# Ordering of the scalar engine's expert-weight copies into the down-projection slots of the MoE half

A Trainium2 kernel in raw Bass, reviewed for correctness before it was run.

## The reference

~~~python
import numpy as np
import jax
import jax.numpy as jnp
def _softmax(x, axis=-1):
    return jax.nn.softmax(x, axis=axis)
def _gelu(x):
    return jax.nn.gelu(x, approximate=True)
def _silu(x):
    return jax.nn.silu(x)
def _sigmoid(x):
    return jax.nn.sigmoid(x)
def _layernorm(x, axis=-1, eps=1e-05):
    m = jnp.mean(x, axis=axis, keepdims=True)
    v = jnp.var(x, axis=axis, keepdims=True)
    return (x - m) / jnp.sqrt(v + eps)
def _scatter_add(tgt, idx, src, axis=0):
    return tgt.at[idx].add(src)
def _segment_sum(src, seg, n):
    return jax.ops.segment_sum(src, seg, n)
kernel_name = 'mk_decoder_preln_d1_seqx_r4_61b5e3'
def setup_inputs(seed: int=0):
    np.random.seed(seed)
    _w = jnp.asarray
    def _rec_inputs():
        import jax
        import jax.numpy as jnp
        _rk = jax.random.key(seed)
        x = 7.22e-05 + 1 * jax.random.normal(jax.random.fold_in(_rk, 1), (16, 256, 256), jnp.float32)
        _lenS = 256 - jax.random.randint(jax.random.fold_in(_rk, 7), (16,), 0, max(1, 256 // 4) + 1, jnp.int32)
        _lenS2 = 256 - jax.random.randint(jax.random.fold_in(_rk, 8), (16,), 0, max(1, 256 // 4) + 1, jnp.int32)
        _ctx_1024P = jax.random.normal(jax.random.fold_in(_rk, 11), (16, 16, 256), jnp.float32)
        _ctx_1024c = jax.random.dirichlet(jax.random.fold_in(_rk, 511), 0.3 * jnp.ones((16,), jnp.float32), (16, 256))
        _ctx_1024t = jnp.einsum('bsk,bkd->bsd', _ctx_1024c, _ctx_1024P)
        _ctx_1024t = _ctx_1024t * jax.lax.rsqrt(jnp.mean(jnp.square(_ctx_1024t)) + 1e-12) * 0.953939
        ctx_1024 = 4.13588e-05 + 0.999923 * (_ctx_1024t + 0.3 * jax.random.normal(jax.random.fold_in(_rk, 611), (16, 256, 256), jnp.float32))
        return (x, ctx_1024)
    x, ctx_1024 = _rec_inputs()
    def _L0_attn_setup():
        import jax, jax.numpy as jnp
        import numpy as np
        B, S, D = (4, 1024, 256)
        key = jax.random.key(seed)
        ks = jax.random.split(key, 7)
        scale = 1.0 / np.sqrt(D)
        return {'x': jax.random.normal(ks[0], (B, S, D), dtype=jnp.float32), 'Wk': jax.random.normal(ks[1], (D, D), dtype=jnp.float32) * scale, 'bk': jax.random.normal(ks[2], (D,), dtype=jnp.float32) * scale, 'Wv': jax.random.normal(ks[3], (D, D), dtype=jnp.float32) * scale, 'bv': jax.random.normal(ks[4], (D,), dtype=jnp.float32) * scale, 'Wq': jax.random.normal(ks[5], (D, D), dtype=jnp.float32) * scale, 'bq': jax.random.normal(ks[6], (D,), dtype=jnp.float32) * scale}
    _L0_attn_all = _L0_attn_setup()
    _L0_attn_in = {k: v for k, v in _L0_attn_all.items() if k in ('Wk', 'bk', 'Wv', 'bv', 'Wq', 'bq')}
    del _L0_attn_all
    def _L0_xattn_setup():
        import jax, jax.numpy as jnp
        import numpy as np
        import math
        NUM_HEADS = 16
        KEY_DIM = 64
        MODEL_DIM = 256
        NEG_INF = -1000000000.0
        def _get_slopes(n):
            def pow2_slopes(n):
                start = 2 ** (-2 ** (-(math.log2(n) - 3)))
                return [start * start ** i for i in range(n)]
            if math.log2(n).is_integer():
                s = pow2_slopes(n)
            else:
                c = 2 ** math.floor(math.log2(n))
                s = pow2_slopes(c) + pow2_slopes(2 * c)[0::2][:n - c]
            return jnp.asarray(s, dtype=jnp.float32)
        key = jax.random.key(seed)
        ks = jax.random.split(key, 11)
        B, S, D = (4, 512, MODEL_DIM)
        P = NUM_HEADS * KEY_DIM
        sd = 1.0 / math.sqrt(D)
        return {'query': jax.random.normal(ks[0], (B, S, D), jnp.float32), 'key': jax.random.normal(ks[1], (B, S, D), jnp.float32), 'value': jax.random.normal(ks[2], (B, S, D), jnp.float32), 'Wq': jax.random.normal(ks[3], (D, P), jnp.float32) * sd, 'bq': jnp.zeros((P,), jnp.float32), 'Wk': jax.random.normal(ks[4], (D, P), jnp.float32) * sd, 'bk': jnp.zeros((P,), jnp.float32), 'Wv': jax.random.normal(ks[5], (D, P), jnp.float32) * sd, 'bv': jnp.zeros((P,), jnp.float32), 'Wo': jax.random.normal(ks[6], (P, D), jnp.float32) * (1.0 / math.sqrt(P)), 'bo': jnp.zeros((D,), jnp.float32)}
    _L0_xattn_all = _L0_xattn_setup()
    _L0_xattn_in = {k: v for k, v in _L0_xattn_all.items() if k in ('Wq', 'bq', 'Wk', 'bk', 'Wv', 'bv', 'Wo', 'bo')}
    del _L0_xattn_all
    def _L0_ffn_setup():
        import jax, jax.numpy as jnp
        import numpy as np
        D_MODEL = 256
        D1, D2 = (32, 32)
        F1, F2 = (64, 64)
        E = 64
        TOP_K = 2
        def kmoe(x_flat, W_router, A, B, scale, bias, d_in1, d_in2, d_out1, d_out2, top_k):
            logits = x_flat @ W_router.T
            vals, idx = jax.lax.top_k(logits, top_k)
            probs = jax.nn.softmax(vals, axis=-1)
            xs = x_flat.reshape(-1, d_in1, d_in2)
            Ag = A[idx]
            Bg = B[idx]
            Y = jnp.einsum('nkoi,nij,nkpj->nkop', Ag, xs, Bg)
            out = jnp.einsum('nkop,nk->nop', Y, probs).reshape(-1, d_out1 * d_out2)
            return out * scale + bias
        key = jax.random.key(seed)
        ks = jax.random.split(key, 12)
        s = 0.02
        return {'x': jax.random.normal(ks[0], (4, 512, D_MODEL), dtype=jnp.float32), 'W_up': jax.random.normal(ks[1], (E, D1 * D2), dtype=jnp.float32) * s, 'A_up': jax.random.normal(ks[2], (E, F1, D1), dtype=jnp.float32) * s, 'B_up': jax.random.normal(ks[3], (E, F2, D2), dtype=jnp.float32) * s, 'scale_up': jnp.ones((1,), dtype=jnp.float32), 'bias_up': jnp.zeros((F1 * F2,), dtype=jnp.float32), 'W_down': jax.random.normal(ks[4], (E, F1 * F2), dtype=jnp.float32) * s, 'A_down': jax.random.normal(ks[5], (E, D1, F1), dtype=jnp.float32) * s, 'B_down': jax.random.normal(ks[6], (E, D2, F2), dtype=jnp.float32) * s, 'scale_down': jnp.ones((1,), dtype=jnp.float32), 'bias_down': jnp.zeros((D1 * D2,), dtype=jnp.float32)}
    _L0_ffn_all = _L0_ffn_setup()
    _L0_ffn_in = {k: v for k, v in _L0_ffn_all.items() if k in ('W_up', 'A_up', 'B_up', 'scale_up', 'bias_up', 'W_down', 'A_down', 'B_down', 'scale_down', 'bias_down')}
    del _L0_ffn_all
    return {'x': x, 'ctx_1024': ctx_1024, 'L0_attn_Wk': _L0_attn_in['Wk'], 'L0_attn_bk': _L0_attn_in['bk'], 'L0_attn_Wv': _L0_attn_in['Wv'], 'L0_attn_bv': _L0_attn_in['bv'], 'L0_attn_Wq': _L0_attn_in['Wq'], 'L0_attn_bq': _L0_attn_in['bq'], 'L0_xattn_Wq': _L0_xattn_in['Wq'], 'L0_xattn_bq': _L0_xattn_in['bq'], 'L0_xattn_Wk': _L0_xattn_in['Wk'], 'L0_xattn_bk': _L0_xattn_in['bk'], 'L0_xattn_Wv': _L0_xattn_in['Wv'], 'L0_xattn_bv': _L0_xattn_in['bv'], 'L0_xattn_Wo': _L0_xattn_in['Wo'], 'L0_xattn_bo': _L0_xattn_in['bo'], 'L0_ffn_W_up': _L0_ffn_in['W_up'], 'L0_ffn_A_up': _L0_ffn_in['A_up'], 'L0_ffn_B_up': _L0_ffn_in['B_up'], 'L0_ffn_scale_up': _L0_ffn_in['scale_up'], 'L0_ffn_bias_up': _L0_ffn_in['bias_up'], 'L0_ffn_W_down': _L0_ffn_in['W_down'], 'L0_ffn_A_down': _L0_ffn_in['A_down'], 'L0_ffn_B_down': _L0_ffn_in['B_down'], 'L0_ffn_scale_down': _L0_ffn_in['scale_down'], 'L0_ffn_bias_down': _L0_ffn_in['bias_down']}
def reference(x, ctx_1024, L0_attn_Wk, L0_attn_bk, L0_attn_Wv, L0_attn_bv, L0_attn_Wq, L0_attn_bq, L0_xattn_Wq, L0_xattn_bq, L0_xattn_Wk, L0_xattn_bk, L0_xattn_Wv, L0_xattn_bv, L0_xattn_Wo, L0_xattn_bo, L0_ffn_W_up, L0_ffn_A_up, L0_ffn_B_up, L0_ffn_scale_up, L0_ffn_bias_up, L0_ffn_W_down, L0_ffn_A_down, L0_ffn_B_down, L0_ffn_scale_down, L0_ffn_bias_down):
    import jax
    import jax.numpy as jnp
    def _L0_attn_ref(x, Wk, bk, Wv, bv, Wq, bq):
        import jax, jax.numpy as jnp
        import numpy as np
        B, S, D = (4, 1024, 256)
        k = jnp.fft.fft(x @ Wk.T + bk)
        v = jnp.fft.fft(x @ Wv.T + bv)
        q = jnp.fft.fft(x @ Wq.T + bq)
        inv_q = jnp.conj(q)
        kv = jnp.cumsum(k * v, axis=1)
        queried = kv * inv_q
        nrm = jnp.sqrt(jnp.sum(jnp.abs(queried) ** 2, axis=-1, keepdims=True))
        queried = queried / (1e-09 + nrm)
        d = x.shape[-1]
        return jnp.real(jnp.fft.ifft(queried)) / np.sqrt(d).astype(np.float32)
    def _L0_xattn_ref(query, key, value, Wq, bq, Wk, bk, Wv, bv, Wo, bo):
        import jax, jax.numpy as jnp
        import numpy as np
        import math
        NUM_HEADS = 16
        KEY_DIM = 64
        MODEL_DIM = 256
        NEG_INF = -1000000000.0
        def _get_slopes(n):
            def pow2_slopes(n):
                start = 2 ** (-2 ** (-(math.log2(n) - 3)))
                return [start * start ** i for i in range(n)]
            if math.log2(n).is_integer():
                s = pow2_slopes(n)
            else:
                c = 2 ** math.floor(math.log2(n))
                s = pow2_slopes(c) + pow2_slopes(2 * c)[0::2][:n - c]
            return jnp.asarray(s, dtype=jnp.float32)
        B, S, _ = query.shape
        H, Kd = (NUM_HEADS, KEY_DIM)
        def split_heads(x):
            return x.reshape(B, S, H, Kd).transpose(0, 2, 1, 3)
        q = split_heads(query @ Wq + bq)
        k = split_heads(key @ Wk + bk)
        v = split_heads(value @ Wv + bv)
        logits = jnp.einsum('bhqd,bhkd->bhqk', q, k) / jnp.sqrt(jnp.float32(Kd))
        i = jnp.arange(S)[:, None]
        j = jnp.arange(S)[None, :]
        causal = jnp.where(i >= j, 0.0, NEG_INF).astype(jnp.float32)
        rel = (i - j).astype(jnp.float32)
        slopes = _get_slopes(H)
        alibi = slopes[:, None, None] * rel
        logits = logits + causal[None, None, :, :] + alibi[None, :, :, :]
        weights = jax.nn.softmax(logits, axis=-1)
        attn = jnp.einsum('bhqk,bhkd->bhqd', weights, v)
        concat = attn.transpose(0, 2, 1, 3).reshape(B, S, H * Kd)
        return concat @ Wo + bo
    def _L0_ffn_ref(x, W_up, A_up, B_up, scale_up, bias_up, W_down, A_down, B_down, scale_down, bias_down):
        import jax, jax.numpy as jnp
        import numpy as np
        D_MODEL = 256
        D1, D2 = (32, 32)
        F1, F2 = (64, 64)
        E = 64
        TOP_K = 2
        def kmoe(x_flat, W_router, A, B, scale, bias, d_in1, d_in2, d_out1, d_out2, top_k):
            logits = x_flat @ W_router.T
            vals, idx = jax.lax.top_k(logits, top_k)
            probs = jax.nn.softmax(vals, axis=-1)
            xs = x_flat.reshape(-1, d_in1, d_in2)
            Ag = A[idx]
            Bg = B[idx]
            Y = jnp.einsum('nkoi,nij,nkpj->nkop', Ag, xs, Bg)
            out = jnp.einsum('nkop,nk->nop', Y, probs).reshape(-1, d_out1 * d_out2)
            return out * scale + bias
        orig_shape = x.shape
        x_flat = x.reshape(-1, D1 * D2)
        h = kmoe(x_flat, W_up, A_up, B_up, scale_up, bias_up, D1, D2, F1, F2, TOP_K)
        h = jax.nn.gelu(h, approximate=False)
        y = kmoe(h, W_down, A_down, B_down, scale_down, bias_down, F1, F2, D1, D2, TOP_K)
        return y.reshape(*orig_shape[:-1], D_MODEL)
    x = x + _L0_attn_ref(_layernorm(x, axis=-1), L0_attn_Wk, L0_attn_bk, L0_attn_Wv, L0_attn_bv, L0_attn_Wq, L0_attn_bq)
    x = x + _L0_xattn_ref(_layernorm(x, axis=-1), ctx_1024, ctx_1024, L0_xattn_Wq, L0_xattn_bq, L0_xattn_Wk, L0_xattn_bk, L0_xattn_Wv, L0_xattn_bv, L0_xattn_Wo, L0_xattn_bo)
    x = x + _L0_ffn_ref(_layernorm(x, axis=-1), L0_ffn_W_up, L0_ffn_A_up, L0_ffn_B_up, L0_ffn_scale_up, L0_ffn_bias_up, L0_ffn_W_down, L0_ffn_A_down, L0_ffn_B_down, L0_ffn_scale_down, L0_ffn_bias_down)
    return x
_drawn_inputs = setup_inputs
def setup_inputs(seed=0):
    import zlib
    import numpy as np
    out = dict(_drawn_inputs(seed))
    spreads = {'L0_xattn_bq': (0.0, 0.321),
     'L0_xattn_bk': (0.0, 0.8),
     'L0_xattn_bv': (0.0, 0.1),
     'L0_xattn_bo': (0.0, 0.1),
     'L0_ffn_bias_up': (0.0, 0.8),
     'L0_ffn_bias_down': (0.0, 0.1)}
    factors = {'L0_attn_Wk': 8.0,
     'L0_attn_bk': 8.0,
     'L0_attn_Wv': 8.0,
     'L0_attn_bv': 8.0,
     'L0_attn_Wq': 8.0,
     'L0_attn_bq': 8.0,
     'L0_ffn_W_up': 8.0,
     'L0_ffn_A_up': 8.0,
     'L0_ffn_B_up': 8.0,
     'L0_ffn_W_down': 8.0,
     'L0_ffn_A_down': 8.0,
     'L0_ffn_B_down': 8.0}
    for name, (base, spread) in spreads.items():
        noise = np.random.default_rng([zlib.crc32(name.encode()), seed]).standard_normal(out[name].shape)
        drawn = base * np.exp(spread * noise) if base else spread * noise
        out[name] = jnp.asarray(drawn.astype(out[name].dtype))
    for name, factor in factors.items():
        out[name] = (out[name] * factor).astype(out[name].dtype)
    return out
~~~

## The kernel before

This version failed with a data race:

~~~text
RaceCondition: Single-core race (core 0)
WRITE(chosen_dn0) without proper synchronization with prior op READ(chosen_dn0) which is PE instruction #7163, but this WRITE is only synchronized with PE instructions through #7157.
Prior Instruction I-5225 :  PE Matmult out=[dt.float32@FA_set+32896:[[512, 64], [1, 64]]] in=[dt.float32@chosen_dn0_set+49792:[[768, 64], [1, 64]], dt.float32@h_set+262401:[[4096, 64], [2, 64]]] start_tensor_calc=True stop_tensor_calc=True tile_size=(64, 64) tile_position=(64, 64) 
Current Instruction I-3556 : ACT TensorCopy out=[dt.float32@chosen_dn0_set+49440:[[768, 64], [352, 2], [1, 32]]] in=[dt.float32@experts_set:R[Activation_tmp_3561][[8192, 64], [1, 64]]] 
~~~

Parts that the change does not touch are left out, as marked.

~~~python
import math
from contextlib import ExitStack
import numpy as np
import concourse.bass as bass
from concourse import mybir
F32 = mybir.dt.float32
I32 = mybir.dt.int32
U32 = mybir.dt.uint32
ALU = mybir.AluOpType
ACT = mybir.ActivationFunctionType
P = 128
BATCH, SEQ, DIM = 16, 256, 256
RT = SEQ // P
CT = DIM // P
HEADS, KEY = 16, 64
PAIRS = HEADS // 2
EXPERTS, TOPK = 64, 2
TOKENS = SEQ * DIM // 1024
D1, F1 = 32, 64
UP_TOK = P // D1
UP_GROUPS = TOKENS // UP_TOK
DN_TOK = 8
DN_GROUPS = TOKENS // DN_TOK
UP_SLOTS, DN_SLOTS = 4, 3
GROUPS = UP_GROUPS + DN_GROUPS
CHOOSERS = {"pool": {"up": range(0, 1), "dn": range(0, 2)},
            "dve": {"up": range(1, 2), "dn": range(2, 5)},
            "act": {"up": range(2, 4), "dn": range(5, 8)}}
LOADED = 4
CHOOSE_PARTS = 2
LN_EPS = 1e-5
BIG = 1.0e9
TOP = 3.0e38
def at(b, per_batch, k):
    return b * per_batch + k
def hold(eng, passed, sem, value):
    eng.wait_ge(sem, value)
    eng.sem_inc(passed, 1)
def spread(ap, axis, n):
    wide = ap.unsqueeze(axis)
# ... lines 41 to 43 left out
def decoder_layer(nc, t, out):
    ctx = ExitStack()
    with ctx:
        def sb(name, shape, dt=F32):
            return ctx.enter_context(nc.sbuf_tensor(name, shape, dt))
        def sem(name):
            return ctx.enter_context(nc.semaphore(name))
# ... lines 51 to 105 left out
        A_UP, B_UP = TOPK * UP_TOK * F1, TOPK * F1
        A_DN, B_DN = DN_TOK * TOPK * D1, DN_TOK // 2 * TOPK * D1
        chosen_up = [sb(f"chosen_up{i}", [P, A_UP + B_UP]) for i in range(UP_SLOTS)]
        chosen_dn = [sb(f"chosen_dn{i}", [P, A_DN + B_DN]) for i in range(DN_SLOTS)]
        yT = sb("yT", [P, CT, SEQ])
        W = [sb(f"W{i}", [P, A_DN // 2]) for i in (0, 1)]
# ... lines 112 to 126 left out
        def bank(name):
            return ctx.enter_context(nc.psum_tensor(name, [P, 512], F32))
        TR, S0, S1, PT, O, FA, FB, G = (bank(n) for n in ("TR", "S0", "S1", "PT", "O", "FA", "FB", "G"))
        S, F, X = [S0, S1], [FA, FB], [O, TR]
# ... lines 131 to 157 left out
        route_spread, pm_ready, offsets_ready = sem("route_spread"), sem("pm_ready"), sem("offsets_ready")
        first_done, W_ready, second_done = sem("first_done"), sem("W_ready"), sem("second_done")
        hidden_in, h_ready, y_kept = sem("hidden_in"), sem("h_ready"), sem("y_kept")
        y_turned, out_ready = sem("y_turned"), sem("out_ready")
        result_free = sem("result_free")
        passed = sem("passed")
        FOURIER_LOADS = 6
        ATTN_LOADS = 10
        FFN_LOADS = 9
# ... lines 167 to 191 left out
        def choose_dn(copy, held, g, tokens):
            to = chosen_dn[g % DN_SLOTS]
            for n in tokens:
                u, half = n // 2, n % 2
# ... lines 196 to 207 left out
        ORDER = [("ln3_stats", None), ("ln1_stats", None), ("ln3", None), ("k_proj", None), ("ln3_turn", None),
# ... lines 209 to 229 left out
        FFN_STEPS = {"ln3_stats", "ln3", "ln3_turn", "x2_bias", "logits_up", "route_top_up", "route_up", "choose", "up",
# ... lines 231 to 253 left out
                sp.wait_ge(out_ready, at(c, 1, 1))
                sp.dma_start(out[c].rearrange("(t p) c -> p t c", p=P), xn3[:, :, :]).then_inc(out_stored, 16)
                sp.wait_ge(out_stored, at(c, 16, 16))
                sp.sem_inc(result_free, 1)
            load(0)
            sp.sem_inc(result_free, 1)
            sp.dma_start(idft[:, :, :], t["idft"].rearrange("(j p) c -> p j c", p=P)).then_inc(attn_tables, 16)
            sp.dma_start(bin_weight[:, :], t["bin_weight"]).then_inc(attn_tables, 16)
            for dst, name in ((wk, "xWk"), (wv, "xWv"), (wq, "xWq"), (wo, "xWo")):
                sp.dma_start(dst[:, :, :], t[name].rearrange("(j p) c -> p j c", p=P)).then_inc(attn_tables, 16)
            for dst, name in ((bq, "xbq"), (bk, "xbk"), (bv, "xbv")):
                sp.dma_start(dst[:, :], t[name]).then_inc(attn_tables, 16)
            sp.dma_start(bo_row, t["xbo"]).then_inc(attn_tables, 16)
            sp.dma_start(neg_bias[:, :, :], t["neg_bias"]).then_inc(ffn_tables, 16)
            for dst, name in ((r_up, "r_up"), (r_dn, "r_dn")):
                sp.dma_start(dst[:, :, :], t[name]).then_inc(ffn_tables, 16)
            for dst, name in ((experts_up, "experts_up"), (experts_dn, "experts_dn"), (bias_up[:, :], "bias_up"),
                              (bias_dn[:, :], "bias_dn")):
                sp.dma_start(dst, t[name]).then_inc(ffn_tables, 16)
            sp.dma_start(scale_up[:, :], t["scale_up"].to_broadcast([P, 1])).then_inc(ffn_tables, 16)
            sp.dma_start(scale_dn[:, :], t["scale_dn"].to_broadcast([P, 1])).then_inc(ffn_tables, 16)
            load(1)
            with sp.Fori(0, BATCH - 2) as c:
                load(c + 2)
                store(c)
            store(BATCH - 2)
            store(BATCH - 1)
        @block.gpsimd
        def _(pool):
            pool.memset(vals[:, :, :, KEY:KEY + 1], 1.0).then_inc(vals_ones, 1)
            pool.memset(ones[:, :], 1.0).then_inc(vals_ones, 1)
            pool.memset(root[:, :], 0.5).then_inc(exponents, 1)
            pool.memset(inv_root[:, :], -0.5).then_inc(exponents, 1)
            for buf in [own] + chosen_up + chosen_dn:
                pool.memset(buf[:, :], 0.0).then_inc(zeroed, 1)
            pool.wait_ge(exponents, 2)
            pool.wait_ge(ffn_tables, 16 * FFN_LOADS)
            def deviation(b, k):
                hold(pool, passed, ln_moments[k], at(b, 2, 2))
                pool.tensor_scalar(var_eps[:, k, :], moments[:, k, :, 1], LN_EPS, None, ALU.add).then_inc(ln_rstd[k], 1)
                pool.wait_ge(ln_rstd[k], at(b, 2, 1))
                pool.tensor_tensor(rstd[:, k, :], var_eps[:, k, :], inv_root[:, :], ALU.pow).then_inc(ln_rstd[k], 1)
            def fpower_root(b):
                pool.wait_ge(fpower_kept, at(b, 1, 1))
                pool.tensor_tensor(fnorm[:, :], fpower[:, :], root[:, :], ALU.pow).then_inc(fnorm_step, 1)
                hold(pool, passed, fnorm_step, at(b, 2, 1))
                pool.tensor_scalar(fnorm[:, :], fnorm[:, :], 1e-9, None, ALU.add).then_inc(fnorm_step, 1)
            def cross(b, k, left, left_sem, left_n, right):
                pool.wait_ge(left_sem, left_n)
                pool.wait_ge(proj_kept, at(b, 26, 12 + 2 * k))
                pool.tensor_tensor(prodB[:, 0:256], left[:, 0:256], right[:, 256:512], ALU.mult).then_inc(crossed, 1)
                pool.tensor_tensor(prodB[:, 256:512], left[:, 256:512], right[:, 0:256], ALU.mult).then_inc(crossed, 1)
                pool.wait_ge(straight, at(b, 2, k + 1))
                hold(pool, passed, crossed, at(b, 4, 2 * k + 2))
                to, zero = (0, 256) if k == 0 else (256, 0)
                pool.tensor_copy(prodB[0:1, to:to + 256], prodA[0:1, 256:512]).then_inc(lane_fixed, 1)
                pool.memset(prodB[0:1, zero:zero + 256], 0.0).then_inc(lane_fixed, 1)
                hold(pool, passed, lane_fixed, at(b, 6, 3 * k + 2))
                pool.memset(prodA[0:1, 256:512], 0.0).then_inc(lane_fixed, 1)
            def bias_x1(b):
                pool.wait_ge(ln_done[1], at(b, 2, 2))
                pool.wait_ge(bias_made, 1)
                pool.tensor_tensor(x1[:, :, :], x1[:, :, :], spread(out_bias[:, :], 1, RT), ALU.add).then_inc(x1_biased, 1)
            def bias_x2(c):
                pool.wait_ge(ln_done[2], at(c, 2, 2))
                pool.tensor_tensor(x2[:, :, :], x2[:, :, :], spread(bias_dn[:, :], 1, RT), ALU.add).then_inc(x2_biased, 1)
            held = {}
            def choose(c, n_part):
                n, part = n_part
                layer = "up" if n < UP_GROUPS else "dn"
                tokens = CHOOSERS["pool"][layer]
                if part == 0:
                    fetch_offsets(held, mybir.EngineType.Pool, n, tokens)
                if n < UP_GROUPS:
                    if n >= UP_SLOTS:
                        hold(pool, passed, second_done, at(c, GROUPS, n - UP_SLOTS + 1))
                    choose_up(pool.tensor_copy, held, n, tokens).then_inc(chosen_pool, 1)
                else:
                    g = n - UP_GROUPS
                    if g >= DN_SLOTS and part == 0:
                        hold(pool, passed, second_done, at(c, GROUPS, n - DN_SLOTS + 1))
                    cut = (len(tokens) + 1) // CHOOSE_PARTS
                    last = choose_dn(pool.tensor_copy, held, g, tokens[:cut] if part == 0 else tokens[cut:])
                    if part == CHOOSE_PARTS - 1:
                        last.then_inc(chosen_pool, 1)
            def route(c, layer):
                hold(pool, passed, offsets_ready, at(c, 2, layer + 1))
            steps = {"choose": choose, "route_up": lambda c: route(c, 0), "route_dn": lambda c: route(c, 1),
                     "ln1": lambda b: deviation(b, 0), "ln2": lambda b: deviation(b, 1), "ln3": lambda c: deviation(c, 2),
                     "product_kv": lambda b: cross(b, 0, kF, proj_kept, at(b, 26, 12), vF),
                     "product_q": lambda b: cross(b, 1, KV, summed, at(b, 2, 2), qF),
                     "fpower": fpower_root, "ln2_turn": bias_x1, "logits_up": bias_x2}
            both_halves(lambda b, c: go(steps, b, c), pool)
        @block.scalar
        def _(act):
            act.wait_ge(folded, 3)
            for i, s in enumerate((S0, S1, PT)):
                act.copy(wf[:, :, i, :], s[:, :].rearrange("p (j f) -> p j f", j=CT)).then_inc(folded_kept, 1)
            act.wait_ge(folded, 4)
            act.copy(bf[:, :, 0:3], TR[:, 0:8].rearrange("p (j i) -> p j i", j=2)[:, :, 0:3]).then_inc(folded_kept, 1)
            act.wait_ge(attn_tables, 16 * ATTN_LOADS)
            act.mul(bq_neg[:, :], bq[:, :], -1.0 / math.sqrt(KEY)).then_inc(folded_kept, 1)
            act.wait_ge(folded, 5)
            act.copy(out_bias[:, :], O[:, 0:DIM]).then_inc(bias_made, 1)
            act.wait_ge(folded_kept, 5)
            def k_proj(b):
                for r in range(4):
                    act.wait_ge(proj_done, at(b, 15, r + 1))
                    for i in range(2):
                        m = 2 * r + i
                        act.activation(kT[:, m, :], k_banks[r][:, i * 256:(i + 1) * 256], ACT.Identity,
                                       bias=bk[:, m:m + 1]).then_inc(proj_kept, 1)
            def keep_xnT(b, k):
                act.wait_ge(xn_turned, at(b, 2, k))
                act.copy(xnT[:, :, :], TR[:, :].rearrange("p (c s) -> p c s", c=CT)).then_inc(xnT_ready, 1)
            def f_proj(b):
                for i, (dst, s) in enumerate(((kF, S0), (vF, S1), (qF, PT))):
                    act.wait_ge(proj_done, at(b, 15, 5 + i))
                    for half in range(2):
                        act.activation(dst[:, half * 256:(half + 1) * 256], s[:, half * 256:(half + 1) * 256],
                                       ACT.Identity, bias=bf[:, half, i:i + 1]).then_inc(proj_kept, 1)
            def v_proj(b, r):
                if isinstance(b, int) and r == 0:
                    act.wait_ge(vals_ones, 2)
                act.wait_ge(proj_done, at(b, 15, 8 + r))
                act.copy(vals[:, r // 2, (r % 2) * 8:(r % 2) * 8 + 8, 0:KEY],
                         v_banks[r][:, :].rearrange("p (h d) -> p h d", d=KEY)).then_inc(proj_kept, 1)
            def inverse(b):
                act.wait_ge(Q_ready, at(b, 2, 2))
                act.activation(Qsq, Q, ACT.Square).then_inc(Qsq_ready, 1)
            def q_proj(b):
                for r in range(4):
                    act.wait_ge(proj_done, at(b, 15, 12 + r))
                    for i in range(2):
                        m = 2 * r + i
                        act.activation(qT[:, m, :], q_banks[r][:, i * 256:(i + 1) * 256], ACT.Identity,
                                       bias=bq_neg[:, m:m + 1], scale=-1.0 / math.sqrt(KEY)).then_inc(proj_kept, 1)
            def head(b, i):
                if i < HEADS:
                    act.wait_ge(scores_masked, at(b, 32, 2 * i + 2))
                    for rt, (lo, hi) in enumerate(((0, 128), (128, 384))):
                        act.activation(probs[i % 3][:, lo:hi], probs[i % 3][:, lo:hi], ACT.Exp,
                                       bias=neg_max[:, i % 3, rt:rt + 1], scale=-1.0).then_inc(probs_ready, 1)
                e = i - 2
                if 0 <= e < HEADS and e % 2 == 0:
                    act.wait_ge(probs_turned, at(b, 16, e + 1))
                    act.copy(probsT[e % 2], PT[:, 0:384]).then_inc(probsT_act, 1)
                if i >= 5 and i % 2 == 1:
                    m = (i - 5) // 2
                    act.wait_ge(pair_turned, at(b, 8, m + 1))
                    act.copy(qT[:, m, :], X[m % 2][:, 0:256]).then_inc(pair_kept, 1)
            def ln3(c):
                act.wait_ge(xn3_turned, at(c, 1, 1))
                act.copy(xn3T[:, :, :], FA[:, :].rearrange("p (c s) -> p c s", c=CT)).then_inc(xn3T_ready, 1)
                act.wait_ge(xn3T_ready, at(c, 1, 1))
                act.wait_ge(zeroed, 1 + UP_SLOTS + DN_SLOTS)
                for n in (0, 1):
                    for il in range(4):
                        act.copy(*own_parts(n, il)).then_inc(own_act, 1)
            def route_exp(c, layer):
                act.wait_ge(gap_ready, at(c, 2, layer + 1))
                act.activation(egap[:, :], gap[:, :], ACT.Exp).then_inc(gap_exp, 1)
            def route(c, layer):
                hold(act, passed, offsets_ready, at(c, 2, layer + 1))
            held = {}
            def choose(c, n_part):
                n, part = n_part
                layer = "up" if n < UP_GROUPS else "dn"
                tokens = CHOOSERS["act"][layer]
                if part == 0:
                    fetch_offsets(held, mybir.EngineType.Activation, n, tokens)
                if n < UP_GROUPS:
                    choose_up(act.copy, held, n, tokens).then_inc(chosen_act, 1)
                else:
                    g = n - UP_GROUPS
                    cut = (len(tokens) + 1) // CHOOSE_PARTS
                    last = choose_dn(act.copy, held, g, tokens[:cut] if part == 0 else tokens[cut:])
                    if part == CHOOSE_PARTS - 1:
                        last.then_inc(chosen_act, 1)
            def up(c, g):
                if g == 0:
                    return
                g -= 1
                act.wait_ge(hidden_in, at(c, 16, g + 1))
                cols = slice(g * UP_TOK * F1, (g + 1) * UP_TOK * F1)
                above = h[F1:P, cols].rearrange("p (n q two) -> p n q two", n=UP_TOK, two=2)[:, :, :, 0]
                odd = pre[g % 2].rearrange("p (n q two) -> p n q two", n=UP_TOK, two=2)[:, :, :, 1]
                act.activation(h[0:F1, cols], pre[g % 2], ACT.Gelu).then_inc(h_ready, 1)
                act.activation(above, odd, ACT.Gelu).then_inc(h_ready, 1)
                second = h[F1:P, cols].rearrange("p (u q two) -> p u q two", u=UP_TOK // 2, two=2)[:, :, :, 1]
                of = pre[g % 2].rearrange("p (u two q) -> p u two q", u=UP_TOK // 2, two=2)[:, :, 1, :]
                act.activation(second, of, ACT.Gelu).then_inc(h_ready, 1)
            steps = {"k_proj": k_proj, "ln1_turn": lambda b: keep_xnT(b, 1), "f_proj": f_proj, "v_proj": v_proj,
                     "inverse": inverse, "ln2_turn": lambda b: keep_xnT(b, 2), "q_proj": q_proj, "head": head,
                     "ln3_turn": ln3, "route_top_up": lambda c: route_exp(c, 0), "route_up": lambda c: route(c, 0),
                     "up": up, "route_top_dn": lambda c: route_exp(c, 1), "route_dn": lambda c: route(c, 1),
                     "choose": choose}
            both_halves(lambda b, c: go(steps, b, c), act)
        @block.tensor
        def _(pe):
            pe.wait_ge(fourier_tables, 16 * FOURIER_LOADS)
            for i, s in enumerate((S0, S1, PT)):
                for ct in range(CT):
                    for j in range(2):
                        mm = pe.matmul(s[:, ct * 256:(ct + 1) * 256], wnat[:, i, j, ct * P:(ct + 1) * P],
                                       dft[:, j, :], start=(j == 0), stop=(j == 1))
                mm.then_inc(folded, 1)
            for half in range(2):
                for j in range(2):
                    mm = pe.matmul(TR[:, 4 * half:4 * half + 3], dft[:, j, half * P:(half + 1) * P],
                                   bnat[:, j, :], start=(j == 0), stop=(j == 1))
            mm.then_inc(folded, 1)
            pe.wait_ge(attn_tables, 16 * ATTN_LOADS)
            pe.wait_ge(bv_spread, 1)
            pe.wait_ge(vals_ones, 2)
            for m in range(PAIRS):
                pe.matmul(O[:, 0:DIM], bv_wide[:, m, :], wo[:, m, :], start=(m == 0), stop=False)
            pe.matmul(O[:, 0:DIM], ones[0:1, :], bo_row, start=False, stop=True).then_inc(folded, 1)
            pe.wait_ge(folded_kept, 5)
            pe.wait_ge(bias_made, 1)
            def k_proj(b):
                pe.wait_ge(ctx_loaded, at(b, 16, 16))
                pe.wait_ge(scores_masked, at(b, 32, 0))
                pe.wait_ge(probsT_act, at(b, 8, 0))
                pe.wait_ge(probsT_dve, at(b, 8, 0))
                pe.wait_ge(x2_done, at(b, 1, 0))
                for r in range(4):
                    for i in range(2):
                        m = 2 * r + i
                        for ct in range(CT):
                            mm = pe.matmul(k_banks[r][:, i * 256:(i + 1) * 256], wk[:, ct, m * P:(m + 1) * P],
                                           ctxT[:, ct, :], start=(ct == 0), stop=(ct == CT - 1))
                    mm.then_inc(proj_done, 1)
            def turn(b, k):
                pe.wait_ge(ln_done[k - 1], at(b, 2, 2))
                if k == 1:
                    pe.wait_ge(pair_kept, at(b, 8, 0))
                else:
                    pe.wait_ge(x1_done, at(b, 2, 2))
                for ct in range(CT):
                    for rt in range(RT):
                        mm = pe.transpose(TR[:, ct * 256 + rt * P:ct * 256 + (rt + 1) * P],
                                          xn[:, rt, ct * P:(ct + 1) * P], ident[:, :])
                mm.then_inc(xn_turned, 1)
            def f_proj(b):
                pe.wait_ge(xnT_ready, at(b, 2, 1))
                for i, s in enumerate((S0, S1, PT)):
                    pe.wait_ge(proj_kept, at(b, 26, 2 * i + 2))
                    for half in range(2):
                        for ct in range(CT):
                            mm = pe.matmul(s[:, half * 256:(half + 1) * 256], wf[:, ct, i, half * P:(half + 1) * P],
                                           xnT[:, ct, :], start=(ct == 0), stop=(ct == CT - 1))
                    mm.then_inc(proj_done, 1)
            def v_proj(b, r):
                pe.wait_ge(proj_kept, at(b, 26, 10 + 2 * r if r < 3 else 8))
                for ct in range(CT):
                    mm = pe.matmul(v_banks[r][:, :], ctxT[:, ct, (r // 2) * P:(r // 2 + 1) * P],
                                   wv[:, ct, (r % 2) * 512:(r % 2 + 1) * 512], start=(ct == 0), stop=(ct == CT - 1))
                mm.then_inc(proj_done, 1)
            def inverse(b):
                pe.wait_ge(Q_ready, at(b, 2, 2))
                pe.wait_ge(proj_kept, at(b, 26, 18))
                for rt in range(RT):
                    for half in range(2):
                        pe.matmul(O[:, rt * 256:(rt + 1) * 256], Q[:, half * 256 + rt * P:half * 256 + (rt + 1) * P],
                                  idft[:, half, :], start=(half == 0), stop=(half == 1))
                pe.wait_ge(Qsq_ready, at(b, 1, 1))
                for rt in range(RT):
                    for half in range(2):
                        mm = pe.matmul(TR[:, rt:rt + 1], Qsq[:, half * 256 + rt * P:half * 256 + (rt + 1) * P],
                                       bin_weight[:, :], start=(half == 0), stop=(half == 1))
                mm.then_inc(inverse_done, 1)
            def q_proj(b):
                pe.wait_ge(xnT_ready, at(b, 2, 2))
                for r in range(4):
                    if r == 3:
                        pe.wait_ge(x1_done, at(b, 2, 2))
                    else:
                        pe.wait_ge(proj_kept, at(b, 26, 15 + r))
                    for i in range(2):
                        m = 2 * r + i
                        for ct in range(CT):
                            mm = pe.matmul(q_banks[r][:, i * 256:(i + 1) * 256], wq[:, ct, m * P:(m + 1) * P],
                                           xnT[:, ct, :], start=(ct == 0), stop=(ct == CT - 1))
                    mm.then_inc(proj_done, 1)
            def head(b, i):
                e = i - 3
                if 0 <= e < HEADS:
                    if e % 2 == 0:
                        pe.wait_ge(probsT_act, at(b, 8, e // 2 + 1))
                    else:
                        pe.wait_ge(probsT_dve, at(b, 8, e // 2 + 1))
                e = i - 2
                if 0 <= e < HEADS:
                    pe.wait_ge(probs_ready, at(b, 32, 2 * e + 2))
                    for j in range(3):
                        mm = pe.transpose(PT[:, j * P:(j + 1) * P], probs[e % 3][:, j * P:(j + 1) * P], ident[:, :])
                    mm.then_inc(probs_turned, 1)
                if i < HEADS:
                    m, lo = i // 2, (i % 2) * KEY
                    if i == 0:
                        pe.wait_ge(proj_kept, at(b, 26, 26))
                    pe.matmul(S[i % 2][:, 0:P], qT[lo:lo + KEY, m, 0:P], kT[lo:lo + KEY, m, 0:P], start=True, stop=True)
                    pe.matmul(S[i % 2][:, P:3 * P], qT[lo:lo + KEY, m, P:2 * P], kT[lo:lo + KEY, m, :],
                              start=True, stop=True).then_inc(scores_done, 1)
                e = i - 3
                if 0 <= e < HEADS:
                    m = e // 2
                    if e % 2 == 0 and m >= 2:
                        pe.wait_ge(pair_kept, at(b, 8, m - 1))
                    to, o = X[m % 2], (e % 2) * RT * (KEY + 1)
                    p = probsT[e % 2]
                    pe.matmul(to[:, o:o + KEY + 1], p[:, 0:P], vals[:, 0, e, :], start=True, stop=True)
                    o += KEY + 1
                    pe.matmul(to[:, o:o + KEY + 1], p[:, P:2 * P], vals[:, 0, e, :], start=True, stop=False)
                    pe.matmul(to[:, o:o + KEY + 1], p[:, 2 * P:3 * P], vals[:, 1, e, :], start=False, stop=True)\
                      .then_inc(pv_done, 1)
                if i >= 5 and i % 2 == 1:
                    turn_pair(b, (i - 5) // 2)
            def turn_pair(b, m):
                pe.wait_ge(pair_normed, at(b, 8, m + 1))
                for rt in range(RT):
                    mm = pe.transpose(X[m % 2][:, rt * P:(rt + 1) * P], pair[m % 2][:, rt, :], ident[:, :])
                mm.then_inc(pair_turned, 1)
            def wo_proj(b):
                pe.wait_ge(pair_kept, at(b, 8, PAIRS))
                for rt in range(RT):
                    for m in range(PAIRS):
                        mm = pe.matmul(O[:, rt * 256:(rt + 1) * 256], qT[:, m, rt * P:(rt + 1) * P], wo[:, m, :],
                                       start=(m == 0), stop=(m == PAIRS - 1))
                mm.then_inc(wo_done, 1)
            def ln3(c):
                pe.wait_ge(ln_done[2], at(c, 2, 2))
                for ct in range(CT):
                    for rt in range(RT):
                        mm = pe.transpose(FA[:, ct * 256 + rt * P:ct * 256 + (rt + 1) * P],
                                          xn3[:, rt, ct * P:(ct + 1) * P], ident[:, :])
                mm.then_inc(xn3_turned, 1)
            def logits_up(c):
                pe.wait_ge(xn3T_ready, at(c, 1, 1))
                pe.wait_ge(ffn_tables, 16 * FFN_LOADS)
                for r in range(UP_TOK):
                    for ct in range(CT):
                        n = r * CT + ct
                        rows = xn3T[:, ct, :].rearrange("p (n r) -> p r n", r=UP_TOK)[:, r, :]
                        mm = pe.matmul(G[0:F1, 0:EXPERTS], rows, r_up[:, n, :], start=(n == 0), stop=(n == 2 * UP_TOK - 1))
                mm.then_inc(logits_done, 1)
            def logits_dn(c):
                pe.wait_ge(h_ready, at(c, 48, 48))
                cols = h[:, :].rearrange("p (n q two) -> p two q n", n=TOKENS, two=2)
                for q in range(F1 // 2):
# ... lines 605 to 609 left out
            def up(c, g):
                if g < UP_GROUPS:
                    pe.wait_ge(chosen_act, at(c, GROUPS, g + 1))
                    pe.wait_ge(chosen_dve, at(c, GROUPS, g + 1))
                    pe.wait_ge(chosen_pool, at(c, GROUPS, g + 1))
                    if g == 0:
                        pe.wait_ge(own_act, at(c, 8, 8))
# ... lines 617 to 619 left out
                if g >= 1:
                    g -= 1
                    pe.wait_ge(W_ready, at(c, GROUPS, g + 1))
                    if g >= 2:
                        pe.wait_ge(hidden_in, at(c, 16, g - 1))
# ... lines 625 to 627 left out
                    for k in range(TOPK):
                        mm = pe.matmul(G[g % 2 * F1:(g % 2 + 1) * F1, 0:n], W[g % 2][:, k * F1:(k + 1) * F1],
                                       chosen_up[g % UP_SLOTS][:, k * n:(k + 1) * n], start=(k == 0), stop=(k == TOPK - 1))
                    mm.then_inc(second_done, 1)
            def dn_first(c, g):
                pe.wait_ge(chosen_act, at(c, GROUPS, UP_GROUPS + g + 1))
                pe.wait_ge(chosen_pool, at(c, GROUPS, UP_GROUPS + g + 1))
                hold(pe, passed, chosen_dve, at(c, GROUPS, UP_GROUPS + g + 1))
                w = TOPK * D1
                for u in range(DN_TOK // 2):
                    both = h[:, (g * DN_TOK // 2 + u) * 2 * F1:(g * DN_TOK // 2 + u + 1) * 2 * F1]
                    for half, token in enumerate((both[0:F1, 0:F1], both[F1:P, :].rearrange("p (q two) -> p q two", two=2)[:, :, 1])):
                        rows = slice(half * F1, (half + 1) * F1)
                        mm = pe.matmul(F[g % 2][rows, u * w:(u + 1) * w], token,
                                       chosen_dn[g % DN_SLOTS][rows, A_DN + u * w:A_DN + (u + 1) * w], start=True, stop=True)
                mm.then_inc(first_done, 1)
            def dn_second(c, g):
                pe.wait_ge(W_ready, at(c, GROUPS, UP_GROUPS + g + 1))
                if g >= 2:
                    pe.wait_ge(y_kept, at(c, 32, 4 * g - 4))
                else:
                    pe.wait_ge(pm_ready, at(c, 6, 6))
                for u in range(DN_TOK // 2):
                    for k in range(TOPK):
                        n = u * TOPK + k
                        mm = pe.matmul(G[g % 2 * F1:g % 2 * F1 + D1, u * 2 * D1:(u + 1) * 2 * D1], W[g % 2][:, n * D1:(n + 1) * D1],
                                       chosen_dn[g % DN_SLOTS][:, n * 2 * D1:(n + 1) * 2 * D1],
                                       start=(k == 0), stop=(k == TOPK - 1))
                mm.then_inc(second_done, 1)
            def final(c):
                pe.wait_ge(y_kept, at(c, 32, 32))
# ... lines 659 to 670 left out
        def _(dve):
            dve.wait_ge(attn_tables, 16 * ATTN_LOADS)
            dve.tensor_copy(bv_wide, spread(bv[:, :], 2, P)).then_inc(bv_spread, 1)
            def ln_moments_of(b, k, src):
                for rt in range(RT):
                    dve.bn_stats(stats[:, k, rt, :], src[:, rt, :]).then_inc(ln_stats[k], 1)
                for rt in range(RT):
                    hold(dve, passed, ln_stats[k], at(b, 2, rt + 1))
                    dve.bn_aggr(moments[:, k, rt, :], stats[:, k, rt, :]).then_inc(ln_moments[k], 1)
            def layernorm(b, k, src, dst):
# ... lines 681 to 717 left out
            def head(b, i):
                if i < HEADS:
                    hold(dve, passed, scores_done, at(b, 16, i + 1))
                    if i == 0:
                        dve.wait_ge(ffn_tables, 16 * FFN_LOADS)
# ... lines 723 to 726 left out
                e = i - 2
                if 0 <= e < HEADS and e % 2 == 1:
                    dve.wait_ge(probs_turned, at(b, 16, e + 1))
                    dve.tensor_copy(probsT[e % 2], PT[:, 0:384]).then_inc(probsT_dve, 1)
                e = i - 3
                if 0 <= e < HEADS and e % 2 == 1:
                    m = e // 2
                    dve.wait_ge(pv_done, at(b, 16, e + 1))
# ... lines 735 to 751 left out
            def spread_tokens(c):
                dve.wait_ge(xn3T_ready, at(c, 1, 1))
                dve.wait_ge(zeroed, 1 + UP_SLOTS + DN_SLOTS)
                for n in (2, 3):
                    for il in range(4):
                        dve.tensor_copy(*own_parts(n, il)).then_inc(own_dve, 1)
            def route_top(c, layer):
                step = 2 * F1 if layer == 0 else 2 * D1
                hold(dve, passed, logits_done, at(c, 2, layer + 1))
                dve.max(top_val[:, :], G[0:F1, 0:EXPERTS]).then_inc(top_found, 1)
                dve.wait_ge(top_found, at(c, 4, 2 * layer + 1))
# ... lines 763 to 790 left out
            def route(c, layer):
                route_keep(c, layer)
                hold(dve, passed, offsets_ready, at(c, 2, layer + 1))
            held = {}
            def choose(c, n_part):
                n, part = n_part
                layer = "up" if n < UP_GROUPS else "dn"
                tokens = CHOOSERS["dve"][layer]
                if part == 0:
                    fetch_offsets(held, mybir.EngineType.DVE, n, tokens)
                if n < UP_GROUPS:
                    choose_up(dve.tensor_copy, held, n, tokens).then_inc(chosen_dve, 1)
                else:
                    g = n - UP_GROUPS
                    cut = (len(tokens) + 1) // CHOOSE_PARTS
                    last = choose_dn(dve.tensor_copy, held, g, tokens[:cut] if part == 0 else tokens[cut:])
                    if part == CHOOSE_PARTS - 1:
                        last.then_inc(chosen_dve, 1)
            def weigh(c, n, width, per_group):
                up_layer = n < UP_GROUPS
                g = n if up_layer else n - UP_GROUPS
                dve.wait_ge(first_done, at(c, GROUPS, n + 1))
                if g == 0:
                    dve.wait_ge(pm_ready, at(c, 6, 4 if up_layer else 6))
# ... lines 815 to 818 left out
            def up(c, g):
                if g < UP_GROUPS:
                    weigh(c, g, F1, TOPK)
                if g >= 1:
                    g -= 1
                    dve.wait_ge(second_done, at(c, GROUPS, g + 1))
                    if g >= 2:
                        dve.wait_ge(h_ready, at(c, 48, 3 * g - 3))
# ... lines 827 to 832 left out
            def keep_y(c, g):
                dve.wait_ge(second_done, at(c, GROUPS, UP_GROUPS + g + 1))
                rows = DN_TOK * 4
                y = G[g % 2 * F1:g % 2 * F1 + D1, 0:DN_TOK * D1].rearrange("p (s c i) -> p i c s", c=CT, i=4)
# ... lines 837 to 872 left out
def kernel(**inputs):
# ... lines 874 to 876 left out
    E = EXPERTS
    def columns(v):
        return v.reshape(-1, P).T
    arrays = {
# ... lines 881 to 891 left out
        "bias_up": np.tile(a["L0_ffn_bias_up"].reshape(F1, F1).T, (2, 1)),
        "bias_dn": np.tile(a["L0_ffn_bias_down"].reshape(4, DIM), (P // 4, 1)),
# ... lines 894 to 898 left out
    t = {k: nc.dram_tensor(f"in_{k}", v.shape, mybir.dt.from_np(v.dtype), kind="ExternalInput").ap() for k, v in arrays.items()}
    out = nc.dram_tensor("out", (BATCH, SEQ, DIM), F32, kind="ExternalOutput").ap()
# ... lines 901 to 904 left out
~~~

## The change

The down-projection groups gather chosen expert matrices into three rotating buffers, `chosen_dn0..2`, filled jointly by the gpsimd, vector and scalar engines. The change makes the scalar engine wait on `second_done` for the group that last used a slot before it starts filling that slot again. This mirrors the wait the gpsimd engine already performs. The wait is placed once per group, ahead of the first of the two copy parts.

~~~diff
--- before.py
+++ after.py
@@ -425,8 +425,10 @@
                 if n < UP_GROUPS:
                     choose_up(act.copy, held, n, tokens).then_inc(chosen_act, 1)
                 else:
                     g = n - UP_GROUPS
+                    if g >= DN_SLOTS and part == 0:
+                        hold(act, passed, second_done, at(c, GROUPS, n - DN_SLOTS + 1))
                     cut = (len(tokens) + 1) // CHOOSE_PARTS
                     last = choose_dn(act.copy, held, g, tokens[:cut] if part == 0 else tokens[cut:])
                     if part == CHOOSE_PARTS - 1:
                         last.then_inc(chosen_act, 1)
~~~

## The check

The check is the build for the chip, then a run in the instruction-level simulator with its race detector on. The run must end, and the outputs must be finite and agree with the reference within bounds. The ways it can end:

A. it passes
B. a data race: two accesses to the same memory (SBUF, PSUM or DRAM) that nothing orders, a PSUM bank conflict among them
C. a semaphore race: a wait that different increments can meet, or an increment or clear that is not ordered with a wait and can change what the wait sees
D. deadlock or hang: instructions wait on each other for ever, whether the build finds the cycle, the simulator stops, or the run times out
E. NaN or inf turns up in an output or on the way
F. wrong values: finite, but they differ from the reference by more than the check allows
G. a read of memory that was never written or still holds another tile's data, or an access out of bounds
H. the build refuses the kernel: no space, an operand or instruction that the hardware rules do not allow, or a check of the builder such as low-precision accumulation
I. the chip stops the program with an error

## The review, before the run

**Where the old race happened.** The racing read has `h` offset 262401 = 64*4096 + 257, so `g*4+u = 2`. That is `dn_first` of group 0, u=2, half=1. The write starts at 49440 = 64*768 + 288, which is token 5, k=0: the scalar engine's first copy for group 3, the next user of slot 0.

PE #7163 is the sixth matmul of `dn_first(0)`, so ACT was ordered only up to the PE instruction just before that group.

Counting PE matmuls gives 25 for setup and 228 per attention half. Assume one matmul per `up` first product, one routing matmul per layer and four final transposes in the elided lines. Then 7157 instructions precede `dn_first(0)` exactly when c=15. That is the last FFN half, which has no attention beside it. In the earlier 15 batches, ACT's `head` waits on `scores_masked` gave the order. In the tail, ACT had no wait after `route_dn`.

**The new wait.** `GROUPS` = 16+8 = 24. For g=3, n=19, the value is `at(c, 24, 17)`, which is 16 up groups plus dn group 0. For g=7 it is 21, which is dn group 4, and 7-3=4 is the same slot. `second_done` is incremented once per group, on the last matmul of `up` or `dn_second`, by PE alone. PE runs in order, so the wait also covers the `dn_first` reads of the B columns. Part 1 follows part 0 on ACT and needs no second wait.

**Slots 0 to 2 of a new batch.** Groups 0..2 have no hold. `route_dn` holds `offsets_ready`, which depends on this batch's `logits_dn`, and PE issues that after the previous batch's `dn_second`. Safe.

**Deadlock.** ACT also serves `head`, so a blocking wait could starve PE if `choose(g)` stood before `dn_second(g-3)` in `ORDER`. The 15 race-free batches argue against this: ACT's copies there were already ordered after those reads, so the new wait is already met in the loop. In the tail the same order applies without heads. `dn_second(g-3)` needs W, `y_kept` or `pm_ready`, and older chosen groups, all earlier steps. No cycle found.

**DVE writes to the same slots (least trusted).** `choose` on DVE still has no hold. It relies on `keep_y`, whose first line is `dve.wait_ge(second_done, at(c, GROUPS, UP_GROUPS + g + 1))`. This is enough if `keep_y(g-3)` precedes `choose(g)` in DVE's order. The order list is elided. If `keep_y` runs under the `dn_second` step, as the naming suggests, the loop evidence puts it earlier. If it is a separate, later step, heads may have hidden a second race of the same kind in the tail.

**Pool writes.** They have the same hold with the same value. Safe.

**W and F.** `weigh(g)` waits `first_done`. If `dn_second(g-2)` precedes `dn_first(g)` on PE, as the two-buffer rotation requires, that frees W. `dn_second(g-2)` waiting on `W_ready` frees the F bank. Neither needs heads.

**G bank.** `dn_second` waits `y_kept` at 4g-4, so group g-2 has been read. Odd and even groups sit at partitions 64 and 0, in different quadrants, which the Trainium skill's PSUM page says do not collide. Safe.

**yT and output.** `final` waits `y_kept` 32, and the store waits `out_ready`. Safe in the lines shown.

**Semaphores and build.** `passed` is never waited on in the lines shown, so more increments from ACT do no harm. ACT already uses `hold` and loop-variable waits, so there is no new instruction form.

**Uninitialised reads.** The `chosen_*` buffers are zeroed by gpsimd at the start. ACT and DVE wait `zeroed` at 1+4+3 = 8, matching eight memsets.

**Numerics.** The copies are fp32 and the change alters no arithmetic. Expert flips at near ties remain a small risk.

Chances: A 76%, B 12%, C 1%, D 4%, E 1%, F 4%, G 1%, H 1%, I 0%.

Forecast: A

## The result

The version passed the check.

## Why

**What the failed run pins down.** The read at `h_set+262401` is 64*4096 + 257, so `g * 4 + u` is 2. That is `dn_first` group 0, u = 2, half = 1, the sixth matmul of the group. Its operand starts at 49792 = 64*768 + 640, and 640 is `A_DN + u * w` (512 + 128).

The write starts at 49440 = 64*768 + 288, with a second block 352 columns on, again at column 640. This matches token 5 with k = 0, the first of the scalar engine's tokens. The next group to use slot 0 is group 3. The writer was ordered only through #7157, six short of #7163, which is just before the group if matmuls alone are numbered.

**The repair.** For g = 3, n is 19 and the wait value is `at(c, GROUPS, n - DN_SLOTS + 1)` = 24c + 17: sixteen up groups plus down group 0. For g = 7 it is 24c + 21, which is down group 4, the same slot.

`second_done` rises once per group, on the last matmul of `up` or `dn_second`. `dn_second` waits `W_ready`. By the repaired code's naming, that follows `weigh`, which waits `first_done`. So `dn_first` of the old group precedes the increment too. TensorE matmuls complete in program order (the Trainium skill, PSUM page), so one increment covers both kinds of read.

**Why part 0.** The cut is `(3 + 1) // 2` = 2, so tokens 5 and 6 are copied in part 0. A wait placed only at part 1 would have left the reported write unguarded. Dropping the `+ 1` gives 24c + 16, met once the up groups end. Using `g` for `n` gives 24c + 1. Either would leave the race. None of these was run.

**The other two writers.** The gpsimd engine already had the same wait. The vector engine has none in `choose`; the nearest wait in the lines shown is `dve.wait_ge(second_done, at(c, GROUPS, UP_GROUPS + g + 1))` in `keep_y`. That is enough if `keep_y(g-3)` comes before `choose(g)`. The step order is left out above; the pass shows that these writes were ordered in this run, not which wait ordered them.

**The up slots.** The lines shown give the scalar engine no `second_done` wait for `chosen_up`. Its `up` step waits `hidden_in`, whose name and place suggest a vector-engine increment after `second_done`. The failed run reached a down-group race without reporting one there, and the passing run is clean.

**No deadlock.** On the scalar engine the new wait stands inside `choose(g)`, ahead of its copies. On TensorE the holder is `dn_second(g-3)`, which needs `W_ready`, and `y_kept` or `pm_ready`. Its chosen matrices come from `choose(g-3)`, earlier in the scalar engine's own order. The run ended, so no ring formed.

**What stays open.** With 25 setup matmuls, 228 per attention half, and assumed counts for the left-out lines, #7157 falls in the last batch. There the attention heads no longer order the scalar engine indirectly. That would explain why no race was reported in earlier batches, but it rests on those assumptions.

## On a chip

On a chip Exp and Gelu are table-based, and a near tie in the top-2 routing could pick another expert than the reference; the Trainium skill's page "ScalarE: Activation LUTs" measures exp off by up to 165 ULP. The scalar engine's new wait rests on a semaphore attached to a matmul, which that skill treats as a true completion signal; no chip run is shown.

## The review in hindsight

The deciding step was working the two addresses back to group 0's sixth matmul and group 3's first copy, then checking the new wait: "For g=3, n=19, the value is `at(c, 24, 17)`, which is 16 up groups plus dn group 0." Together with the once-per-group increment, that closes the reported race for the scalar engine's copies of groups 3 to 7; groups 0 to 2 of a new batch rest on `offsets_ready`, which the review treats separately.

The deadlock argument was also well aimed. It used the batches that, by its count, had raised no race to place the copies after the old reads. The review kept its largest doubt on the vector engine, whose step order is left out above.

One real gap: the review never treats the scalar engine's copies into `chosen_up`, which carry no `second_done` wait in the lines shown. The line `act.wait_ge(hidden_in, at(c, 16, g + 1))` was there to be cited as their likely indirect ordering, though the increment of `hidden_in` and the step order are left out. The gap did not change the outcome.

## What to carry to other kernels

When several engines fill one rotating buffer, check for each writer separately what orders it behind the last reader of that slot; a wait on one engine does not by itself order the others. Be wary of order that comes only through unrelated work interleaved in a loop, and examine the final trip where that work is missing. Check the wait value for the first and last reuse, and see that it stands before the first write of the slot and not a later part.
